# A change to a kernel

A Trainium2 kernel in Tile. Each change is traced through the code before it is run; then its result is given, and at the end why.

## The inputs

From the reference program:

~~~python
kernel_name = 'mk_recurrent_d2_jaxref_r8_6fe09d'
~~~

The reference program's inputs, by name, type and shape:

~~~text
L0_attn_x: float32 [2, 512, 256]
L0_attn_norm_scale: float32 [256]
L0_attn_in_proj_w: float32 [256, 1284]
L0_attn_conv_weight: float32 [4, 512]
L0_attn_conv_bias: float32 [512]
L0_attn_A_log: float32 [4]
L0_attn_dt_bias: float32 [4]
L0_attn_D: float32 [512]
L0_attn_out_proj_w: float32 [512, 256]
L0_ffn_gate_w: float32 [8, 256]
L0_ffn_fc1_w: float32 [8, 704, 256]
L0_ffn_fc2_w: float32 [8, 704, 256]
L0_ffn_proj_w: float32 [8, 256, 704]
L1_attn_Wq: float32 [2048, 256]
L1_attn_Wk: float32 [512, 256]
L1_attn_Wv: float32 [512, 256]
L1_attn_Wo: float32 [256, 2048]
L1_ffn_gamma: float32 [256]
L1_ffn_beta: float32 [256]
L1_ffn_weight: float32 [256, 256]
L1_ffn_bias: float32 [256]
L1_ffn_alpha: float32 [256]
~~~

## The kernel

This version passes the check below. Parts that the changes do not touch are left out, as marked.

~~~python
from contextlib import ExitStack
import concourse.bass as bass
import concourse.tile as tile
from concourse import mybir
from concourse._compat import with_exitstack
from concourse.masks import make_identity
F32 = mybir.dt.float32
AF = mybir.ActivationFunctionType
ALU = mybir.AluOpType
AX = mybir.AxisListType
P = 128
B, T, C = 2, 512, 256
NT = B * T // P
TPB = T // P
KC = C // P
DI, NH = 512, 4
E, I = 8, 704
OWN = 2 * P
REST = 32
RPB = P // REST
RESTS = 2 * (B * T - OWN) // REST
BLK = 2 * E + RESTS // RPB
MANY = 3
PIECE = 512
PIECES = 9
WID1 = 4 * PIECE + 2 * 384
# ... lines 27 to 33 stand in the diff
_at = 0
for _n, _w in (
    ("norm", KC), ("convw", 16), ("convb", NH), ("D", NH), ("gamma", KC), ("beta", KC),
    ("alog", NH), ("dtb", NH), ("fbias", C), ("falpha", C),
):
    SM[_n] = (_at, _w)
    _at += _w
SMALL = _at
SOON = SM["fbias"][0]
@with_exitstack
def fused_kernel(
    ctx: ExitStack,
    tc: tile.TileContext,
    x: bass.AP,
    small: bass.AP,
    in_w: bass.AP,
    out_w: bass.AP,
    gate_w: bass.AP,
    moe: bass.AP,
    wq: bass.AP,
    wk: bass.AP,
    wv: bass.AP,
    wo: bass.AP,
    ffn_w: bass.AP,
    rope: bass.AP,
    out: bass.AP,
):
    nc = tc.nc
    V, S, G, PE = nc.vector, nc.scalar, nc.gpsimd, nc.tensor
    const = ctx.enter_context(tc.tile_pool(name="const", bufs=1))
    stat = ctx.enter_context(tc.tile_pool(name="stat", bufs=2))
    mem = ctx.enter_context(tc.tile_pool(name="mem", bufs=1))
    mctx, wctx = ExitStack(), ExitStack()
    mw = mctx.enter_context(tc.tile_pool(name="mwork", bufs=2))
    ep = wctx.enter_context(tc.tile_pool(name="experts", bufs=2, side="right"))
    rp = wctx.enter_context(tc.tile_pool(name="router", bufs=1, side="right"))
    dram = ctx.enter_context(tc.tile_pool(name="dram", bufs=1, space=bass.MemoryType.DRAM))
    pctx = ExitStack()
    psum = pctx.enter_context(tc.tile_pool(name="psum", bufs=4, space=bass.MemoryType.PSUM))
    def bank_a():
        return psum.tile([P, 512], F32, tag="A", name="bank_a")
    def bank_b():
        return psum.tile([P, 512], F32, tag="B", name="bank_b")
    later, turns, written = [], [0], [0] * 8
    def bank(width=512):
        if not later:
            return bank_b()
# ... lines 81 to 85 left out
    x_sb = mem.tile([P, NT, C], F32, tag="x", name="x_sb")
    for t in range(NT):
        (nc.sync, nc.scalar)[t % 2].dma_start(x_sb[:, t, :], xv[:, t, :])
    sm = const.tile([P, SMALL], F32, tag="small", name="sm")
    nc.sync.dma_start(sm[:, :SOON], small[:, :SOON])
    w_z = mem.tile([P, KC, DI], F32, tag="w_z", name="w_z")
    w_in = mem.tile([P, KC, in_w.shape[1] - DI], F32, tag="w_in", name="w_in")
    for k in range(KC):
        nc.sync.dma_start(w_in[:, k, :], in_w[k * P : (k + 1) * P, DI:])
    def par(name):
        a, w = SM[name]
        return sm[:, a : a + w]
    gw = const.tile([P, KC, QUARTER], F32, tag="gw", name="gw")
    nc.gpsimd.memset(gw, 0.0)
    nc.sync.dma_start(gw[:, :, :E], gate_w.rearrange("(k p) e -> p k e", p=P))
    for k in range(KC):
        nc.sync.dma_start(w_z[:, k, :], in_w[k * P : (k + 1) * P, :DI])
    nc.sync.dma_start(sm[:, SOON:], small[:, SOON:])
    eps = {1e-5: const.tile([P, 1], F32, tag="eps", name="eps")}
    G.memset(eps[1e-5], 1e-5)
    warm = const.tile([P, 1], F32, tag="warm", name="warm")
    S.activation(warm, eps[1e-5], AF.Sqrt)
    ident = const.tile([P, P], F32, tag="ident", name="ident")
    make_identity(nc, ident)
    ones = const.tile([P, P], F32, tag="ones", name="ones")
    G.memset(ones, 1.0)
    upper = const.tile([P, P], F32, tag="upper", name="upper")
    G.memset(upper, 1.0)
    G.affine_select(out=upper, in_=upper, compare_op=ALU.is_ge, fill=0.0, base=0,
                    pattern=[[1, P]], channel_multiplier=-1)
    negm = const.tile([P, P], F32, tag="negm", name="negm")
    G.memset(negm, 0.0)
    G.affine_select(out=negm, in_=negm, compare_op=ALU.is_ge, fill=NEG, base=0,
                    pattern=[[1, P]], channel_multiplier=-1)
    cmask = const.tile([P, 2, T], F32, tag="cmask", name="cmask")
    G.memset(cmask, 0.0)
    for o, part, base in ((0, slice(0, P), 0), (1, slice(0, P // 2), P // 2),
                          (1, slice(P // 2, P), 0)):
        G.affine_select(out=cmask[part, o, T - P :], in_=cmask[part, o, T - P :],
                        compare_op=ALU.is_ge, fill=NEG, base=base, pattern=[[-1, P]],
                        channel_multiplier=1)
    thr = const.tile([P, RESTS // 2], F32, tag="thr", name="thr")
    G.iota(thr, [[REST, RESTS // 2]], base=OWN, channel_multiplier=0,
           allow_small_or_imprecise_dtypes=True)
    blk = const.tile([P, BLK], F32, tag="blk", name="blk")
# ... lines 131 to 138 stand in the diff
    G.iota(beyond, [[-OWN, E]], base=(E - 1) * OWN, channel_multiplier=0,
           allow_small_or_imprecise_dtypes=True)
    rest = const.tile([P, RESTS], F32, tag="rest", name="rest")
    G.iota(rest, [[1, RESTS]], base=0, channel_multiplier=0, allow_small_or_imprecise_dtypes=True)
    prow = const.tile([P, PIECES], F32, tag="prow", name="prow")
    G.iota(prow, [[E * P, PIECES]], base=0, channel_multiplier=1,
           allow_small_or_imprecise_dtypes=True)
    rows = dram.tile([B * T, C], F32, tag="rows", name="rows")
    chosen = dram.tile([2 * B * T, C], F32, tag="chosen", name="chosen")
    first = const.tile([P, NT, E], F32, tag="first", name="first")
    for e in range(E):
        G.memset(first[:, :, e : e + 1], float(E - e))
    def root(var, e, name):
        n = var.shape[1]
        r = stat.tile([P, n], F32, tag="rs_r", bufs=4, name=f"{name}_r")
        S.activation(r, var, AF.Sqrt, bias=eps[e])
        v = stat.tile([P, n], F32, tag="rs_v", name=f"{name}_v")
        V.tensor_scalar(v, var, e, None, ALU.add)
        return r, v, name
    def roots(mv, name):
        var = mv[:, :, 1]
        v = stat.tile([P, 2 * TPB], F32, tag="rs_v2", name=f"{name}_v")
        V.tensor_scalar(v[:, :TPB], var, 1e-5, None, ALU.add)
        V.tensor_scalar(v[:, TPB:], var, 1.0 + 1e-6, 1e-11, ALU.mult, ALU.add)
        r = stat.tile([P, 2 * TPB], F32, tag="rs_r2", name=f"{name}_r")
        S.activation(r, v, AF.Sqrt)
        return r, v, name
    def rooted(rv):
        r, v, name = rv
        V.reciprocal(r, r)
        a = stat.tile([P, r.shape[1]], F32, tag=f"rs_a{r.shape[1]}", name=f"{name}_a")
        V.tensor_tensor(a, r, r, ALU.mult)
        V.tensor_tensor(a, a, v, ALU.mult)
        V.tensor_scalar(a, a, -0.5, 1.5, ALU.mult, ALU.add)
        V.tensor_tensor(r, r, a, ALU.mult)
        return r
    def moments(src, t, mv, name):
        st = stat.tile([P, 6], F32, tag="bn", name=f"{name}_bn{t}")
        V.bn_stats(st, src[:, t, :])
        V.bn_aggr(mv[:, t % mv.shape[1], :], st)
    def moments_of(b, name):
        return stat.tile([P, TPB, 2], F32, tag="mv", name=f"{name}_mv{b}")
# ... lines 181 to 190 left out
    def to_features(src, b, evacuate):
        for k in range(KC):
            ps = bank() if later else bank_a()
            for i in range(TPB):
                PE.transpose(ps[:, i * P : (i + 1) * P],
                             src[:, b * TPB + i, k * P : (k + 1) * P], ident)
            evacuate(k, ps)
    def batch(b):
        return slice(b * T, (b + 1) * T)
    w_out = mem.tile([P, NH, C], F32, tag="w_out", name="w_out")
    xn = mem.tile([P, NT, C], F32, tag="xn", name="xn")
    xT = mem.tile([P, KC, B * T], F32, tag="xT", name="xT")
    hn = mem.tile([P, NT, C], F32, tag="s0", name="hn")
    hT = [mem.tile([P, KC, T], F32, tag=f"hT{b}", name=f"hT{b}") for b in range(B)]
    gT = [mem.tile([P, NH, T], F32, tag=f"gT{b}", name=f"gT{b}") for b in range(B)]
    BC = mem.tile([P, 2, B * T], F32, tag="BC", name="BC")
# ... lines 207 to 209 left out
    def features(b, col, ps):
        for k in range(KC):
            w = w_z[:, k, col : col + P] if col < DI else w_in[:, k, col - DI : col - DI + P]
            PE.matmul(ps, lhsT=w, rhs=hT[b][:, k, :],
# ... lines 214 to 220 left out
    def routed(b):
# ... lines 222 to 224 left out
        to_features(xn, b, lambda k, ps: S.copy(xT[:, k, batch(b)], ps))
# ... lines 226 to 229 left out
    def narrow(weights, source):
        ps = bank_b()
        for g in range(GROUPS):
            for k in range(KC):
                PE.matmul(ps[g * QUARTER : (g + 1) * QUARTER, : 2 * P], lhsT=weights(k),
                          rhs=source(g, k), start=(k == 0), stop=(k == KC - 1))
        return ps
    def by_token(sb):
        ps = bank_b()
        for j in range(2):
            PE.transpose(ps[:, j * P : (j + 1) * P], sb[:, j * P : (j + 1) * P], ident)
# ... lines 241 to 243 left out
    def routed(b):
# ... lines 245 to 247 left out
        to_features(xn, b, lambda k, ps: S.copy(xT[:, k, batch(b)], ps))
# ... lines 249 to 251 left out
    def rt(name, shape, dtype=F32):
        return rp.tile([P, *shape], dtype, tag=name, name=name)
    def over(ap, *shape):
        return ap.to_broadcast([P, *shape])
    r = rt("r", [NT, E])
    chosen_by = rt("chosen_by", [2, NT, E])
    def top(n):
        name = str(n + 1)
        m = rt(f"m_{name}", [NT])
        V.tensor_reduce(m, r, AX.X, ALU.max)
        oh = chosen_by[:, n]
        V.tensor_tensor(oh, r, over(m.unsqueeze(2), NT, E), ALU.is_equal)
        V.tensor_tensor(oh, oh, first, ALU.mult)
        f = rt(f"f_{name}", [NT])
        V.tensor_reduce(f, oh, AX.X, ALU.max)
        V.tensor_tensor(oh, oh, over(f.unsqueeze(2), NT, E), ALU.is_equal)
        return m, oh
    sums = [rt(f"sums{i}", [4 + NT + 1, E]) for i in range(2)]
    for a in sums:
        G.memset(a, 0.0)
    both = rt("both", [1 + NT + 1, E])
    G.memset(both, 0.0)
    counted = NT * E, (NT + 1) * E
    nrest = [rt(f"nrest{i}", [4 + E]) for i in range(2)]
    for a in nrest:
        G.memset(a, 0.0)
    def wide(name, t):
        return mw.tile([P, NH, P], F32, tag=name, name=f"{name}{t}")
    def lent(tag, name, *shape):
        n = 1
        for d in shape:
            n *= d
        flat = mw.tile([P, NH, P], F32, tag=tag, name=name).rearrange("p h n -> p (h n)")[:, :n]
        if len(shape) == 1:
            return flat
        names = "abc"[: len(shape)]
        return flat.rearrange(f"p ({' '.join(names)}) -> p {' '.join(names)}",
                              **dict(zip(names, shape)))
    weights, by_expert = {}, moe.rearrange("(n e p) c -> e p n c", n=PIECES, p=P)
    def weights_of(e):
        w = ep.tile([P, WID1], F32, tag="w", name=f"w{e}")
        nc.sync.dma_start(w[:, : 4 * PIECE].rearrange("p (n c) -> p n c", n=4), by_expert[e, :, :4])
        nc.sync.dma_start(w[:, 4 * PIECE :].rearrange("p (n c) -> p n c", n=2),
                          by_expert[e, :, 4:6, :384])
        weights[e] = [w]
    def last_weights_of(e):
        wp = ep.tile([P, WID2], F32, tag="wp", name=f"wp{e}", bufs=1)
        nc.sync.dma_start(wp.rearrange("p (n c) -> p n c", n=3), by_expert[e, :, 6:])
        weights[e].append(wp)
    s0 = mem.tile([P, NT, C], F32, tag="s0", name="s0")
    ssmT = [mem.tile([P, NH, T], F32, tag=f"ssmT{b}", name=f"ssmT{b}") for b in range(B)]
    BT, CT = BC[:, 0, :], BC[:, 1, :]
    Btok = mem.tile([P, NT, P], F32, tag="Btok", name="Btok")
    dtr = mem.tile([P, NT, NH], F32, tag="dtr", name="dtr")
    pads = {}
    def conv_in(b, h):
        ps = features(b, DI + h * P, bank_b())
        pad = mw.tile([P, T + 3], F32, tag="pad", name=f"pad{b}_{h}", bufs=NH)
# ... lines 310 to 312 left out
    def convolved(b, h):
        pad = pads.pop((b, h))
        cv = mw.tile([P, T], F32, tag="cv", name=f"cv{b}_{h}")
# ... lines 316 to 322 left out
    def states_by_token(b):
        ps = bank_b()
        for i in range(TPB):
            t = b * TPB + i
            PE.transpose(ps[:, i * P : (i + 1) * P], BT[:, t * P : (t + 1) * P], ident)
        S.copy(Btok[:, b * TPB : (b + 1) * TPB, :].rearrange("p t n -> p (t n)"), ps)
    def small_tile(name):
        return mem.tile([P, NT * NH], F32, tag=name, name=name)
# ... lines 331 to 333 left out
    ab = mem.tile([P, NH], F32, tag="ab", name="ab")
    la = mem.tile([P, NT, NH], F32, tag="la", name="la")
    cum = mem.tile([P, NT, NH], F32, tag="cum", name="cum")
    def softplus(steps=[]):
        def all_steps():
            V.tensor_scalar(wq_, ea, 2.0, None, ALU.add)
            yield
            V.reciprocal(wq_, wq_)
            yield
            V.tensor_tensor(wq_, wq_, ea, ALU.mult)
            yield
            V.tensor_tensor(w2, wq_, wq_, ALU.mult)
            yield
            V.tensor_scalar(gg, w2, 1.0 / 15.0, None, ALU.mult)
            yield
            for n in (13, 11, 9, 7, 5, 3):
                V.scalar_tensor_tensor(gg, gg, 1.0 / n, w2, ALU.add, ALU.mult)
                yield
            V.scalar_tensor_tensor(gg, gg, 1.0, wq_, ALU.add, ALU.mult)
            yield
            V.tensor_scalar(w2, z, 0.0, None, ALU.max)
            yield
            V.scalar_tensor_tensor(dt, gg, 2.0, w2, ALU.mult, ALU.add)
            yield
            V.scalar_tensor_tensor(la, dt3, -1.0, ab.unsqueeze(1).to_broadcast([P, NT, NH]),
                                   ALU.mult, ALU.mult)
        return all_steps()
    def running_sums():
        ps = bank_b()
        PE.matmul(ps[:, : NT * NH], lhsT=upper, rhs=la.rearrange("p t h -> p (t h)"),
# ... lines 364 to 368 left out
    def spread(b, i0):
        t = b * TPB + i0
        rl = wide("rl", t)
        V.tensor_tensor(rl, upper.unsqueeze(1).to_broadcast([P, NH, P]),
                        la[:, t, :].unsqueeze(2).to_broadcast([P, NH, P]), ALU.mult)
        parts[t] = rl
    def decays(b, i0):
        t = b * TPB + i0
        ti = slice(i0 * P, (i0 + 1) * P)
        cps = bank_b()
        cumb = heads(cps)
        PE.matmul(cps, lhsT=ones, rhs=parts[t].rearrange("p h n -> p (h n)"), start=True, stop=True)
        ec = wide("ec", t)
        S.activation(ec, cumb, AF.Exp)
        xps = bank_b()
        for h in range(NH):
            PE.transpose(xps[:, h * P : (h + 1) * P], ssmT[b][:, h, ti], ident)
        L = wide("L", t)
        for h in range(NH):
            V.scalar_tensor_tensor(L[:, h, :], cumb[:, h, :], cum[:, t, h : h + 1], negm,
                                   ALU.subtract, ALU.add)
        dte = mw.tile([P, NH], F32, tag="dte", name=f"dte{t}")
        V.tensor_tensor(dte, cumb[:, :, P - 1], cum[:, t, :], ALU.subtract)
        S.activation(L, L, AF.Exp)
        S.activation(dte, dte, AF.Exp)
        xdt = wide("xdt", t)
        V.tensor_tensor(xdt, heads(xps), dt3[:, t, :].unsqueeze(2).to_broadcast([P, NH, P]),
                        ALU.mult)
        parts[t] = ec, L, xdt, dte
    def weighed(b, i0):
        t = b * TPB + i0
        tk = slice(t * P, (t + 1) * P)
        ec, L, xdt, dte = parts[t]
        cb = bank_b()
        PE.matmul(cb[:, :P], lhsT=BT[:, tk], rhs=CT[:, tk], start=True, stop=True)
        V.tensor_tensor(L, cb[:, :P].unsqueeze(1).to_broadcast([P, NH, P]), L, ALU.mult)
        cs = xe = None
        if i0 < TPB - 1:
            xe = wide("xe", t)
            V.tensor_tensor(xe, xdt, dte.unsqueeze(2).to_broadcast([P, NH, P]), ALU.mult)
        if i0 > 0:
            cs = wide("cs", t)
            V.tensor_tensor(cs, CT[:, tk].unsqueeze(1).to_broadcast([P, NH, P]), ec, ALU.mult)
        parts[t] = (ec, L, xdt, cs, xe)
    def outputs(b, i0):
        t = b * TPB + i0
        ec, L, xdt, cs, xe = parts[t]
        state = states[b]
        if xe is not None:
            sps = bank_b()
            PE.matmul(sps, lhsT=Btok[:, t, :], rhs=xe.rearrange("p h n -> p (h n)"),
                      start=True, stop=True)
            new = mw.tile([P, NH, P], F32, tag=f"state{b}", name=f"state{t}")
# ... lines 422 to 428 left out
        yps = bank_b()
        for h in range(NH):
            y = yps[:, h * P : (h + 1) * P]
            PE.matmul(y, lhsT=xdt[:, h, :], rhs=L[:, h, :], start=True, stop=state is None)
            if state is not None:
                PE.matmul(y, lhsT=state[:, h, :], rhs=cs[:, h, :], start=False, stop=True)
        parts[t] = yps
    held = []
    def passed(b, i0):
        t = b * TPB + i0
        ti = slice(i0 * P, (i0 + 1) * P)
        if b and not held:
            held.append(mem.tile([P, NH, T], F32, tag="xT", name="held"))
# ... lines 442 to 449 left out
    def projected_out(b, i0):
        ops = bank_b()
        for h in range(NH):
            PE.matmul(ops[:, :C], lhsT=parts[b * TPB + i0][:, h, :], rhs=w_out[:, h, :],
# ... lines 454 to 458 left out
    def rows_of(buf, src, at):
        G.indirect_dma_start(out=buf, out_offset=None, in_=src[:, :],
# ... lines 461 to 464 left out
    def returned(n, ps, name):
        o = ep.tile([P, C], F32, tag="o", name=f"o{name}")
        S.mul(o, ps, wt[:, n : n + 1])
        G.indirect_dma_start(out=chosen[:, :],
# ... lines 469 to 471 left out
    def gathered(e):
        xgs = [ep.tile([P, C], F32, tag=f"xg{i}", name=f"xg{e}_{i}", bufs=1) for i in halves_of]
# ... lines 474 to 476 left out
    def turned(e, xgs):
        ps = bank_a()
        for k in range(KC):
            for i in halves_of:
                a = k * OWN + i * P
                PE.transpose(ps[:, a : a + P], xgs[i][:, k * P : (k + 1) * P], ident)
# ... lines 483 to 485 left out
    def chunk_at(f, m, k):
        if m < 4:
            return (2 * f + k) * PIECE + m * P
        return 4 * PIECE + k * 384 + (0, 2)[f] * P if m == 4 else 4 * PIECE + k * 384 + P
    def hidden(hid, w, xgT, groups, name):
        def into(*chunks):
            ps = bank_a()
            for i, (f, m) in enumerate(chunks):
                for k in range(KC):
                    a = chunk_at(f, m, k)
                    PE.matmul(ps[:, i * OWN : (i + 1) * OWN], lhsT=w[:, a : a + P],
# ... lines 497 to 499 left out
        for m in groups:
            to = ep.tile([P, 2 * OWN], F32, tag="hid", name=f"hid{name}_{m}", bufs=4)
            hid.append(to)
            one = into((0, m), (0, m + 1))
            S.activation(to, one, AF.Silu)
            if m < 4:
                two = into((1, m), (1, m + 1))
                V.tensor_tensor(to, to, two, ALU.mult)
            else:
                two = into((1, m))
                V.tensor_tensor(to[: P // 2, OWN:], to[: P // 2, OWN:], one[P // 2 :, OWN:],
                                ALU.mult)
                V.tensor_tensor(to[:, :OWN], to[:, :OWN], two[:, :OWN], ALU.mult)
    def project(e, ws, hid):
        wp = ws[1]
        for i in halves_of:
            ps = bank_a()
            for j in range(6):
                a = j % 2 * OWN + i * P
                PE.matmul(ps[:, :C], lhsT=hid[j // 2][:, a : a + P], rhs=wp[:, j * C : (j + 1) * C],
                          start=(j == 0), stop=(j == 5))
            returned(2 * e + i, ps[:, :C], f"{e}_{i}")
    def within(b, i0):
        outputs(b, i0)
        passed(b, i0)
        if b == 0:
            gated(b, i0)
    def out_of(b, i0):
        projected_out(b, i0)
        scanned(b, i0)
    xgs, xgTs, hids = {}, {}, {}
    def expert_slots(e):
        xgs[e] = gathered(e)
    def expert_turned(e):
        xgTs[e] = turned(e, xgs.pop(e))
    def expert_hidden(e, *groups):
        hidden(hids.setdefault(e, []), weights[e][0], xgTs[e], groups, e)
    def expert_end(e):
        project(e, weights[e], hids.pop(e))
    def rests(q):
        n, held_by = 2 * E + q, {}
        def quarter(g):
            return slice(g * REST, (g + 1) * REST)
# ... lines 543 to 556 stand in the diff
        xgT = lent("state0", f"xgTr{q}", KC * P)
        V.tensor_copy(xgT, ps[:, : KC * P])
        hq = lent("yg", f"hr{q}_0", PIECE), lent("yg", f"hr{q}_1", I - PIECE)
        hqT = [mw.tile([P, T + 3], F32, tag="pad", name=f"hrT{q}_{i}", bufs=NH) for i in range(2)]
        G.memset(hqT[1][I % P :, P : 2 * P], 0.0)
        yield
        for f, width in ((0, PIECE), (1, PIECE), (2, 384)):
            ps = bank_b()
            for k in range(KC):
                buf = held_by.pop(2 * f + k)
                for g in range(RPB):
# ... lines 568 to 574 stand in the diff
                V.tensor_tensor(hq[0], hq[0], ps, ALU.mult)
            else:
                S.activation(hq[1], ps[:, : I - PIECE], AF.Silu)
                for a, b, w in ((0, 2 * P, P), (P, P + P // 2, P // 2)):
                    V.tensor_tensor(hq[1][:, a : a + w], hq[1][:, a : a + w], ps[:, b : b + w],
                                    ALU.mult)
            yield
        for a, b in ((0, 4), (4, 6)):
            ps = bank_b()
            for j in range(a, b):
                w, at = min(P, I - j * P), (j - a) * P
                PE.transpose(ps[:w, at : at + P], hq[j // 4][:, at : at + w], ident)
            if a == 0:
                V.tensor_copy(hqT[0][:, : 4 * P], ps)
            else:
                V.tensor_copy(hqT[1][:, :P], ps[:, :P])
                V.tensor_copy(hqT[1][: I % P, P : 2 * P], ps[: I % P, P : 2 * P])
        yield
        ps = bank_b()
        for i in range(6, PIECES):
            buf = held_by.pop(i)
            for j in range(2 * (i - 6), 2 * (i - 6) + 2):
                for g in range(RPB):
                    at = j % 4 * P + g * REST
                    PE.matmul(ps[quarter(g), :C], lhsT=hqT[j // 4][:, at : at + REST],
                              rhs=buf[:, g, j % 2 * C : (j % 2 + 1) * C],
                              start=(j == 0), stop=(j == 5))
            load(i + 2)
            if i + 1 < PIECES:
                yield
        returned(n, ps[:, :C], f"r{q}")
    def early_weights():
        w_k = mem.tile([P, KC, KV * HD], F32, tag="hT0", name="w_k")
        nc.sync.dma_start(w_k, wk.rearrange("(k p) n -> p k n", p=P))
        rw = mem.tile([P, 2 * T + KC * C], F32, tag="w_in", name="rw")
        nc.sync.dma_start(rw[:, : 2 * T].rearrange("p (n t) -> p n t", n=2), rope)
        nc.sync.dma_start(rw[:, 2 * T :].rearrange("p (o c) -> p o c", o=KC),
                          ffn_w.rearrange("(o p) c -> p o c", p=P))
# ... lines 613 to 618 stand in the diff
        begun = roots(mv[0], "ln00")
        moments(x_sb, TPB, mv[1], "ln0")
        r0 = rooted(begun)
        normed(hn, x_sb, range(TPB), mv[0], r0[:, TPB:])
        scaled(0)
        for t in range(TPB + 1, NT):
            moments(x_sb, t, mv[1], "ln0")
        begun = roots(mv[1], "ln01")
        normed(xn, x_sb, range(TPB), mv[0], r0)
        r1 = rooted(begun)
        normed(xn, x_sb, range(TPB, NT), mv[1], r1)
        normed(hn, x_sb, range(TPB, NT), mv[1], r1[:, TPB:])
        states_in(0, 0)
        states_in(0, 1)
        routed(0)
        routed(1)
        weights_of(0)
        last_weights_of(0)
        nc.sync.dma_start(w_out, out_w.rearrange("(h p) c -> p h c", p=P))
        weights_of(1)
        conv_in(0, 0)
        ps = narrow(lambda k: gw[:, k, :],
                    lambda g, k: xT[:, k, g * 2 * P : (g + 1) * 2 * P])
        lg = lent("rl", "lg", 2 * P)
        V.tensor_copy(lg, ps[:, : 2 * P])
        V.tensor_copy(in_pairs(r), by_token(lg)[..., :E])
        scaled(1)
        m1, oh1 = top(0)
        V.scalar_tensor_tensor(r, oh1, -3.0e38, r, ALU.mult, ALU.add)
        m2, oh2 = top(1)
        V.tensor_tensor(both[:, 1 : 1 + NT], oh1, oh2, ALU.add)
        ran = slice(4, 4 + NT)
        V.tensor_tensor(sums[0][:, ran], both[:, 1 : 1 + NT], both[:, :NT], ALU.add)
        V.tensor_tensor(sums[1][:, ran], sums[0][:, ran], sums[0][:, 2 : 2 + NT], ALU.add)
        V.tensor_tensor(sums[0][:, ran], sums[1][:, ran], sums[1][:, :NT], ALU.add)
        V.tensor_tensor(m2, m2, m1, ALU.subtract)
        conv_in(0, 1)
        ps = narrow(lambda k: w_in[:, k, o_dt - DI : o_dt - DI + QUARTER],
                    lambda g, k: hT[g // 2][:, k, g % 2 * 2 * P : (g % 2 + 1) * 2 * P])
        dts = lent("L", "dts", 2 * P)
        S.copy(dts, ps[:, : 2 * P])
        states_by_token(0)
        dps = by_token(dts)
        V.tensor_tensor(in_pairs(dtr), dps[..., :NH],
                        par("dtb").unsqueeze(1).unsqueeze(1).to_broadcast([P, GROUPS, 2, NH]),
                        ALU.add)
        ps = bank_b()
        PE.matmul(ps[:, : counted[1]], lhsT=upper, rhs=both[:, 1:].rearrange("p t e -> p (t e)"),
                  start=True, stop=False)
        PE.matmul(ps[:, : counted[1]], lhsT=ones,
                  rhs=sums[0][:, 3 : 4 + NT].rearrange("p t e -> p (t e)"),
                  start=False, stop=True)
        S.activation(m2, m2, AF.Exp)
        S.activation(ab, par("alog"), AF.Exp)
        S.activation(ea, z, AF.Abs)
        S.activation(ea, ea, AF.Exp, scale=-1.0)
        states_in(1, 0)
        rank = rt("rank", [NT, E])
        V.tensor_tensor(rank.rearrange("p t e -> p (t e)"), ps[:, : counted[0]],
                        both[:, 1 : 1 + NT].rearrange("p t e -> p (t e)"), ALU.subtract)
        over_thr = lent("xe", "over_thr", E, RESTS // 2)
        V.tensor_tensor(over_thr, over(ps[:, counted[0] : counted[1]].unsqueeze(2), E, RESTS // 2),
                        over(thr.unsqueeze(1), E, RESTS // 2), ALU.is_gt)
        V.tensor_reduce(nrest[0][:, 4:], over_thr, AX.X, ALU.add)
        V.tensor_tensor(nrest[1][:, 4:], nrest[0][:, 4:], nrest[0][:, 3 : 3 + E], ALU.add)
        V.tensor_tensor(nrest[0][:, 4:], nrest[1][:, 4:], nrest[1][:, 2 : 2 + E], ALU.add)
        V.tensor_tensor(nrest[1][:, 4:], nrest[0][:, 4:], nrest[0][:, :E], ALU.add)
        ends, to_rest = nrest[1][:, 4:], rt("to_rest", [E])
        V.scalar_tensor_tensor(to_rest, nrest[1][:, 3 : 3 + E], float(REST), beyond, ALU.mult, ALU.add)
        at = rt("at", [NT, E])
        V.scalar_tensor_tensor(at, rank, float(OWN), over(to_rest.unsqueeze(1), NT, E),
                               ALU.is_ge, ALU.mult)
        V.tensor_tensor(rank, rank, over(begin.unsqueeze(1), NT, E), ALU.add)
        V.tensor_tensor(at, at, rank, ALU.add)
        ohp = rt("ohp", [2, NT, E])
        V.tensor_tensor(ohp, chosen_by, over(at.unsqueeze(1), 2, NT, E), ALU.mult)
        sl, bl = rt("sl", [2 * NT]), rt("bl", [2 * NT])
        V.tensor_reduce(sl, ohp.rearrange("p n t e -> p (n t) e"), AX.X, ALU.add)
        V.tensor_scalar(bl, sl, 1.0 / P, (1.0 - P) / (2 * P), ALU.mult, ALU.add)
        V.tensor_scalar(bl, bl, ROUND, None, ALU.add)
        V.tensor_scalar(bl, bl, ROUND, None, ALU.subtract)
        V.scalar_tensor_tensor(sl, bl, -float(P), sl, ALU.mult, ALU.add)
        states_in(1, 1)
        conv_in(0, 2)
# ... lines 703 to 738 stand in the diff
        V.tensor_scalar(tok, tokf, 0.0, None, ALU.max)
        expert_slots(0)
        res = rt("res", [BLK])
# ... lines 742 to 749 stand in the diff
        gates(0, (1,))
        running_sums()
        gates(0, (2,))
        expert_turned(0)
        expert_slots(1)
        spread(0, 0)
        gates(0, (3,))
        count = rt("count", [1], mybir.dt.int32)
        V.tensor_copy(count, ends[:, E - 1 : E])
        convolved(0, 1)
        expert_hidden(0, 0)
        convolved(0, 2)
        expert_hidden(0, 2)
        expert_turned(1)
# ... lines 764 to 769 stand in the diff
        expert_end(0)
        last_weights_of(1)
        weights_of(2)
        weighed(0, 0)
        decays(0, 1)
        expert_hidden(1, 2)
        expert_turned(2)
        expert_slots(3)
        weighed(0, 1)
        within(0, 0)
        spread(0, 2)
        expert_hidden(1, 4)
        expert_hidden(2, 0)
        within(0, 1)
        decays(0, 2)
        expert_end(1)
        last_weights_of(2)
        weights_of(3)
        out_of(0, 0)
        weighed(0, 2)
        spread(0, 3)
        expert_hidden(2, 2)
        expert_turned(3)
        expert_slots(4)
        within(0, 2)
        expert_hidden(2, 4)
        decays(0, 3)
        out_of(0, 1)
        expert_hidden(3, 0)
        weighed(0, 3)
        expert_end(2)
        last_weights_of(3)
        weights_of(4)
        out_of(0, 2)
        conv_in(1, 0)
        within(0, 3)
        expert_hidden(3, 2)
        expert_turned(4)
        expert_slots(5)
        convolved(1, 0)
# ... lines 810 to 826 stand in the diff
        convolved(1, 2)
        w_k, cs_t, w_f = early_weights()
        expert_end(3)
        last_weights_of(4)
        weights_of(5)
        convolved(1, 3)
        spread(1, 0)
        expert_hidden(4, 2)
        decays(1, 0)
        expert_turned(5)
        expert_slots(6)
        expert_hidden(4, 4)
        next(few)
        weighed(1, 0)
        spread(1, 1)
        expert_hidden(5, 0)
        within(1, 0)
        expert_end(4)
        last_weights_of(5)
        weights_of(6)
        decays(1, 1)
        expert_hidden(5, 2)
        next(few)
        weighed(1, 1)
        expert_turned(6)
        expert_slots(7)
        expert_hidden(5, 4)
        within(1, 1)
        spread(1, 2)
        expert_hidden(6, 0)
        decays(1, 2)
        expert_end(5)
        last_weights_of(6)
        weights_of(7)
        next(few)
        weighed(1, 2)
        expert_hidden(6, 2)
        expert_turned(7)
        spread(1, 3)
# ... lines 866 to 873 stand in the diff
        next(few)
        weighed(1, 3)
        expert_hidden(7, 4)
        for _ in few:
            pass
    tc.no_sync_barrier()
    tc.mark_branch_hint_location("more", 0, engines=[mybir.EngineType.PE])
    expert_end(7)
    used = nc.values_load(count[0:1, 0:1], min_val=0, max_val=RESTS,
                          skip_runtime_bounds_check_because="a sum of ceilings of shares of 2 B T")
    def more(some):
        for q in some:
            for _ in rests(q):
                pass
    with tc.If(used > RPB, label="more"):
        more(range(1, MANY))
        with tc.If(used > MANY * RPB):
            more(range(MANY, RESTS // RPB))
    wctx.close()
    aw = ctx.enter_context(tc.tile_pool(name="awork", bufs=2, side="right"))
    w_q = aw.tile([P, KC, PAIRS * P], F32, tag="w_q", name="w_q", bufs=1)
    x1 = x_sb
    def fetched(b):
        y1 = aw.tile([P, TPB, C], F32, tag=f"pr{b}", name=f"y1_{b}")
        by_tile = chosen.rearrange("(s p) c -> p s c", p=P)
        for t in range(b * TPB, (b + 1) * TPB, 2):
            nc.sync.dma_start(xn[:, t : t + 2, :], by_tile[:, t : t + 2, :])
            (nc.sync if b else nc.scalar).dma_start(y1[:, t % TPB : t % TPB + 2, :], by_tile[:, NT + t : NT + t + 2, :])
        return y1
    def activated(b, y1):
        for i in range(TPB):
            y = xn[:, b * TPB + i, :]
            G.tensor_tensor(y, y, y1[:, i, :], ALU.add)
            S.activation(y, y, AF.Silu)
    def residual(t, mv):
        y = xn[:, t, :]
        V.tensor_tensor(y, y, s0[:, t, :], ALU.mult)
        V.tensor_tensor(x1[:, t, :], y, x_sb[:, t, :], ALU.add)
        moments(x1, t, mv, "ln1")
    x1T = mem.tile([P, KC, B * T], F32, tag="xT", name="x1T")
    def normed1(b, mv):
        normed(xn, x1, range(b * TPB, (b + 1) * TPB), mv, rooted(root(mv[:, :, 1], 1e-5, f"ln1{b}")))
    def features1(b):
        to_features(xn, b, lambda k, ps: S.copy(x1T[:, k, batch(b)], ps))
    def signs_of_weights():
        nmean = stat.tile([P, KC], F32, tag="nmean", name="nmean")
        V.tensor_reduce(nmean, w_f, AX.X, ALU.add)
# ... lines 921 to 923 left out
    def weights_of_signs():
        wsT = mem.tile([P, KC, C], F32, tag="w_out", name="wsT")
        for k in range(KC):
            ps = bank(C)
            for o in range(KC):
                PE.transpose(ps[:, o * P : (o + 1) * P], w_f[:, o, k * P : (k + 1) * P], ident)
            S.copy(wsT[:, k, :], ps[:, :C])
        return wsT
    def gate(t, aT, wsT, g1):
        ps = bank(C)
        i = t % TPB
        for k in range(KC):
            PE.matmul(ps[:, :C], lhsT=aT[:, k, i * P : (i + 1) * P], rhs=wsT[:, k, :],
# ... lines 937 to 940 left out
    def rotated(dst, ps, scale, name, between=None):
# ... lines 942 to 948 left out
    def projected(w, n, b):
        ps = bank()
        for k in range(KC):
            PE.matmul(ps, lhsT=w[:, k, n * P : (n + 1) * P], rhs=x1T[:, k, batch(b)],
# ... lines 953 to 955 left out
    def key(b, m):
        if m == 0:
            kT[b] = mem.tile([P, KV // 2, T], F32, tag=f"gT{b}", name=f"kT{b}")
        rotated(kT[b][:, m, :], projected(w_k, m, b), HD**-0.5, f"k{b}_{m}")
    def value(b, i):
        if i == 0:
            v_sb[b] = mem.tile([P, TPB, KV * HD], F32, tag=f"ssmT{b}", name=f"v{b}")
        t = b * TPB + i
        ps = bank()
        for k in range(KC):
            PE.matmul(ps, lhsT=x1T[:, k, t * P : (t + 1) * P], rhs=late_weights[0][:, k, :],
# ... lines 967 to 976 left out
    def query(b, c, between=None):
        q = aw.tile([P, T], F32, tag="q", name=f"q{b}_{c}")
        rotated(q, projected(w_q, c, b), 1.0, f"q{b}_{c}", between)
        return q
    last = TPB - 1
    def scores(b, c, q):
        m = c // 4
        w = dict(
            nmax=[aw.tile([P, TPB], F32, tag=f"nmax{hh}", name=f"nmax{b}_{c}_{hh}")
                  for hh in range(2)],
            den=aw.tile([P, 2, last], F32, tag="den0", name=f"den{b}_{c}_0"),
            den3=aw.tile([P, 2], F32, tag="den1", name=f"den{b}_{c}_1"),
            pr=[aw.tile([P, PACK], F32, tag=f"pr{hh}", name=f"pr{b}_{c}_{hh}")
                for hh in range(2)],
            ps={})
        for tiles in ((0, 1), (2,), (3,)):
            ready = written[turns[0] % 8], written[(turns[0] + 1) % 8]
            pss = [bank(sum(i + 1 for i in tiles) * P) for _ in range(2)]
            for i in tiles:
                a = sum((k + 1) * P for k in tiles if k < i)
                cols = slice(a, a + (i + 1) * P)
                w["ps"][i] = [p[:, cols] for p in pss]
                for part in range(2):
                    to = slice(part * HD, (part + 1) * HD)
                    for hh in range(2):
                        half = slice(hh * HD, (hh + 1) * HD)
                        n = 2 * i + (part ^ (i & 1))
                        full = (n + 1) * HD if ready[hh] >= cols.stop else (i + 1) * P
                        PE.matmul(pss[hh][to, a : a + full], lhsT=q[half, n * HD : (n + 1) * HD],
                                  rhs=kT[b][half, m, :full], start=True, stop=True)
        return w
    def span(i):
        return slice(row_at[i], row_at[i] + (i + 1) * P)
# ... lines 1010 to 1026 left out
    def transposes_begun(b, c):
        return [late.tile([P, PACK], F32, tag="pt", name=f"pt{b}_{c}_{hh}", bufs=3)
                for hh in range(2)]
    def transposed(pts, pr, n):
        for hh in range(2):
            ps = bank(widths[n])
            for (j, i), (bk, col) in place.items():
                if bk == n:
                    at = row_at[i] + j * P
                    PE.transpose(ps[:, col : col + P], pr[hh][:, at : at + P], ident)
            S.copy(pts[hh][:, bank_at[n] : bank_at[n] + widths[n]], ps[:, : widths[n]])
    def values(b, c, pts):
        pv = bank()
        for j in range(TPB):
# ... lines 1041 to 1043 left out
            for hh in range(2):
                g = 2 * (c // 4) + hh
                PE.matmul(pv[hh * HD : (hh + 1) * HD, j * P :],
# ... lines 1047 to 1050 left out
    def summed(ps, b, i, pairs):
        for c in pairs:
            PE.matmul(ps[:, :C], lhsT=oTs[b][:, c, i * P : (i + 1) * P],
# ... lines 1054 to 1062 left out
    def query_weights(n):
        at = slice(n * half_q, (n + 1) * half_q)
        nc.sync.dma_start(w_q[:, :, at], wq.rearrange("(k p) n -> p k n", p=P)[:, :, at])
    tc.no_sync_barrier()
    with tc.manual_schedule():
# ... lines 1068 to 1076 left out
        w_v = mem.tile([P, KC, KV * HD], F32, tag="hT1", name="w_v")
        nc.scalar.dma_start(w_v, wv.rearrange("(k p) n -> p k n", p=P))
        late_weights.append(w_v)
# ... lines 1080 to 1088 left out
        y1s.append(fetched(1))
# ... lines 1090 to 1095 left out
        mvs.append(moments_of(1, "ln1"))
# ... lines 1097 to 1100 left out
    psum2 = ctx.enter_context(
        tc.tile_pool(name="late_psum", bufs=1, space=bass.MemoryType.PSUM))
    later += [psum2.tile([P, 512], F32, tag=f"bank{i}", name=f"bank{i}") for i in range(8)]
    made, oTs = {}, {}
    def signs_in(b):
        mv = stat.tile([P, TPB, 2], F32, tag="mv2", name=f"ln2_mv{b}")
        for i in range(TPB):
            st = stat.tile([P, 6], F32, tag="bn", name=f"ln2_bn{b}_{i}")
# ... lines 1109 to 1118 left out
    def signs_of(b):
        aT = mem.tile([P, KC, T], F32, tag="Btok", name=f"aT{b}")
# ... lines 1121 to 1124 left out
    def gates1(*ts):
        if "g1" not in made:
            made["g1"] = mem.tile([P, NT, C], F32, tag="s0", name="g1")
        for t in ts:
            gate(t, made["aT"], made["wsT"], made["g1"])
    def projection_weights():
        made["w_o"] = []
        wv_o = wo.rearrange("(n p) c -> p n c", p=P)
        for i, tag in enumerate(("xn", "BC")):
            half = mem.tile([P, PAIRS // 2, C], F32, tag=tag, name=f"w_o{i}")
            nc.sync.dma_start(half, wv_o[:, i * PAIRS // 2 : (i + 1) * PAIRS // 2, :])
            made["w_o"].append(half)
# ... lines 1137 to 1170 left out
    with tc.manual_schedule():
        prev = done = None
        for n, (b, c) in enumerate(work):
# ... lines 1174 to 1182 left out
            def between():
                V.reciprocal(w["den"], w["den"])
# ... lines 1185 to 1188 left out
            for hh in range(2):
                for i in range(last):
                    normalised(w, i, hh, G)
# ... lines 1192 to 1204 left out
            V.reciprocal(w["den3"], w["den3"])
# ... lines 1206 to 1218 left out
        pss = [bank(C) for _ in range(2)]
# ... lines 1220 to 1233 left out
def kernel(**inputs):
# ... lines 1235 to 1257 left out
        at, w = SM[name]
        small[:, at : at + w] = v
    f1, f2 = (a[f"L0_ffn_{n}_w"].transpose(0, 2, 1) for n in ("fc1", "fc2"))
    front = PIECE + P
    mixed = np.concatenate((f1[..., PIECE:front], f1[..., front:], f2[..., front:],
                            f2[..., PIECE:front]), axis=2)
    moe = np.zeros((PIECES, E, P, PIECE), np.float32)
    for n, w in enumerate((f1, f2, mixed)):
        w = w[..., :PIECE].reshape(E, KC, P, -1).transpose(1, 0, 2, 3)
# ... lines 1267 to 1269 left out
    moe[6:] = proj.reshape(E, 3, 2, P, C).transpose(1, 0, 3, 2, 4).reshape(3, E, P, PIECE)
# ... lines 1271 to 1282 left out
    arrays = {
# ... lines 1284 to 1288 left out
        "moe": moe.reshape(PIECES * E * P, PIECE),
# ... lines 1290 to 1297 left out
    args = [
        nc.dram_tensor(f"in_{n}", v.shape, mybir.dt.from_np(v.dtype), kind="ExternalInput").ap()
        for n, v in arrays.items()
    ]
    args.append(nc.dram_tensor("out_x", (B * T, C), F32, kind="ExternalOutput").ap())
# ... lines 1303 to 1306 left out
~~~

## The check

Each version is built for the chip and then run in the instruction-level simulator with its race detector on. The run must end, and the outputs must be finite and agree with the reference within bounds. A version can fail by a data race, a semaphore race, a deadlock, NaN or inf, wrong values, a read of memory that it has not written, or a refusal by the build. The simulator fills memory that was never written with NaN and refuses most reads of bytes that still belong to an earlier tile. Tile gives a tile its slot at its first write; tiles of one tag take their slots in the order in which the code first writes them, while other ready work may be reordered; a deadlock over slots is found when the kernel is built.

## Change 1, to the kernel above

~~~diff
--- before.py
+++ after.py
@@ -27,7 +27,7 @@
 WID2 = 6 * C
 BIG = 4096.0
 ROUND = 12582912.0
-QUARTER = 32
+QUARTER, HALF = 32, 64
 PAIRS, KV, HD = 16, 8, 64
 NEG = -1.0e30
 SM = {}
@@ -131,8 +131,9 @@
     G.iota(blk, [[1, BLK]], base=0, channel_multiplier=0, allow_small_or_imprecise_dtypes=True)
     slot = const.tile([P, P], F32, tag="slot", name="slot")
     G.iota(slot, [[1, P]], base=0, channel_multiplier=0, allow_small_or_imprecise_dtypes=True)
-    token = const.tile([P, 2 * NT], F32, tag="token", name="token")
-    G.iota(token, [[P, 2 * NT]], base=1, channel_multiplier=1, allow_small_or_imprecise_dtypes=True)
+    told = const.tile([P, 2, NT, 2], F32, tag="told", name="told")
+    G.iota(told.rearrange("p n t m -> p (n t) m")[:, :, 0], [[P, 2 * NT]], base=1,
+           channel_multiplier=1, allow_small_or_imprecise_dtypes=True)
     begin = const.tile([P, E], F32, tag="begin", name="begin")
     G.iota(begin, [[OWN, E]], base=0, channel_multiplier=0, allow_small_or_imprecise_dtypes=True)
     beyond = const.tile([P, E], F32, tag="beyond", name="beyond")
@@ -543,14 +544,19 @@
         def load(i):
             if i >= PIECES:
                 return
-            buf = mem.tile([P, RPB, PIECE], F32, tag=("gT0", "ssmT0")[i % 2], name=f"piece{q}_{i}")
+            tag = "xT" if q == i == 0 else ("ssmT0", "gT0")[i % 2]
+            buf = mem.tile([P, RPB, PIECE], F32, tag=tag, name=f"piece{q}_{i}")
             for g in range(RPB):
                 rows_of(buf[:, g, :], moe, wrow[:, RPB * q + g, i : i + 1])
             held_by[i] = buf
+        load(0)
+        if q == 0:
+            yield
         xg = lent("state0", f"xgr{q}", C)
         slots(n, xg)
-        load(0)
         load(1)
+        if q == 0:
+            load(2)
         ps = bank_b()
         for k in range(KC):
             PE.transpose(ps[:, k * P : (k + 1) * P], xg[:, k * P : (k + 1) * P], ident)
@@ -568,7 +574,8 @@
                     PE.matmul(ps[quarter(g), :width],
                               lhsT=xgT[:, k * P + g * REST : k * P + (g + 1) * REST],
                               rhs=buf[:, g, :width], start=(k == 0), stop=(k == KC - 1))
-                load(2 * f + k + 2)
+                if q + f + k > 0:
+                    load(2 * f + k + 2)
             if f == 0:
                 S.activation(hq[0], ps, AF.Silu)
             elif f == 1:
@@ -613,6 +620,9 @@
         return (w_k, rw[:, : 2 * T].rearrange("p (n t) -> p n t", n=2),
                 rw[:, 2 * T :].rearrange("p (o c) -> p o c", o=KC))
     with tc.manual_schedule():
+        ps = bank_b()
+        for _ in range(14):
+            PE.matmul(ps[:, :P], lhsT=ident, rhs=ident, start=True, stop=True)
         mv = [moments_of(b, "ln0") for b in range(B)]
         for t in range(TPB):
             moments(x_sb, t, mv[0], "ln0")
@@ -703,36 +713,45 @@
         conv_in(0, 3)
         states_by_token(1)
         ohb = lent("ec", "ohb", 2 * NT, BLK)
-        vals = [lent("cs", f"vals{n}", NT, 2, BLK) for n in range(2)]
+        vals = [lent("cs", f"vals{n}", NT, HALF) for n in range(2)]
+        ohs = {}
+        for c, n in ((0, 0), (0, 1), (1, 0), (1, 1)):
+            ohs[n, c] = mw.tile([P, TPB, P], F32, tag=("rl", "L")[n], name=f"ohs{n}_{c}")
+        def slots_of(n, c):
+            some = sl[:, n * NT + c * TPB : n * NT + (c + 1) * TPB]
+            V.tensor_tensor(ohs[n, c], over(slot.unsqueeze(1), TPB, P),
+                              over(some.unsqueeze(2), TPB, P), ALU.is_equal)
+        for n in range(2):
+            G.memset(vals[n][:, :, 2 * BLK :], 0.0)
         V.tensor_tensor(ohb, over(blk.unsqueeze(1), 2 * NT, BLK), over(bl.unsqueeze(2), 2 * NT, BLK),
                         ALU.is_equal)
-        p12 = rt("p12", [2, NT])
-        V.tensor_scalar(p12[:, 0], m2, 1.0, None, ALU.add)
-        V.reciprocal(p12[:, 0], p12[:, 0])
-        V.tensor_tensor(p12[:, 1], m2, p12[:, 0], ALU.mult)
+        V.tensor_scalar(told[:, 0, :, 1], m2, 1.0, None, ALU.add)
+        V.reciprocal(told[:, 0, :, 1], told[:, 0, :, 1])
+        V.tensor_tensor(told[:, 1, :, 1], m2, told[:, 0, :, 1], ALU.mult)
         for n in range(2):
-            some = slice(n * NT, (n + 1) * NT)
-            V.tensor_tensor(vals[n][:, :, 0], ohb[:, some],
-                            over(token[:, some].unsqueeze(2), NT, BLK), ALU.mult)
-            V.tensor_tensor(vals[n][:, :, 1], ohb[:, some], over(p12[:, n].unsqueeze(2), NT, BLK),
-                            ALU.mult)
-            ohss = []
-            for c in range(n * NT, (n + 1) * NT, TPB):
-                ohs = mw.tile([P, TPB, P], F32, tag=("rl", "L")[c // TPB % 2], name=f"ohs{c}")
-                V.tensor_tensor(ohs, over(slot.unsqueeze(1), TPB, P),
-                                over(sl[:, c : c + TPB].unsqueeze(2), TPB, P), ALU.is_equal)
-                ohss.append((c, ohs))
-            if n == 0:
-                tab = bank_b()
-            for c, ohs in ohss:
-                for i in range(TPB):
-                    PE.matmul(tab[:, : 2 * BLK], lhsT=ohs[:, i, :],
-                              rhs=vals[n][:, c % NT + i].rearrange("p m n -> p (m n)"),
-                              start=(c + i == 0), stop=(c + i == 2 * NT - 1))
+            V.tensor_tensor(vals[n][:, :, : 2 * BLK].rearrange("p t (m n) -> p t m n", m=2),
+                            ohb[:, n * NT : (n + 1) * NT].unsqueeze(2).to_broadcast(
+                                [P, NT, 2, BLK]),
+                            told[:, n].unsqueeze(3).to_broadcast([P, NT, 2, BLK]), ALU.mult)
+            slots_of(n, 0)
+        for n in range(2):
+            slots_of(n, 1)
+        ps = bank_b()
+        for t in range(NT):
+            for n in range(2):
+                PE.matmul(ps[n * HALF : (n + 1) * HALF, :P], lhsT=vals[n][:, t, :],
+                          rhs=ohs[n, t // TPB][:, t % TPB, :], start=(t == 0), stop=(t == NT - 1))
         plus = softplus()
         for _ in range(6):
             next(plus)
+        by_block = lent("xdt", "by_block", P)
+        V.tensor_copy(by_block, ps[:, :P])
         gates(0, (0,))
+        ps = bank_b()
+        PE.transpose(ps[:, :P], by_block, ident)
+        tab = rt("tab", [2 * BLK])
+        V.tensor_copy(tab, ps[:, : 2 * BLK])
+        V.tensor_tensor(tab, tab, ps[:, HALF : HALF + 2 * BLK], ALU.add)
         tokf, tok = rt("tokf", [BLK]), rt("tok", [BLK], mybir.dt.int32)
         V.tensor_scalar(tokf, tab[:, :BLK], float(B * T), -float(B * T), ALU.is_gt, ALU.mult)
         V.scalar_tensor_tensor(tokf, tab[:, :BLK], -1.0, tokf, ALU.add, ALU.add)
@@ -742,8 +761,7 @@
         V.tensor_scalar(res, tab[:, :BLK], 0.0, BIG, ALU.is_equal, ALU.mult)
         dest = rt("dest", [BLK], mybir.dt.int32)
         V.scalar_tensor_tensor(dest, tab[:, :BLK], -1.0, res, ALU.add, ALU.add)
-        wt = rt("wt", [BLK])
-        V.tensor_copy(wt, tab[:, BLK : 2 * BLK])
+        wt = tab[:, BLK:]
         for _ in plus:
             pass
         convolved(0, 0)
@@ -764,6 +782,16 @@
         convolved(0, 3)
         expert_hidden(0, 4)
         expert_slots(2)
+        past, er = lent("xdt", "past", RESTS, E), rt("er", [RESTS])
+        V.tensor_tensor(past, over(rest.unsqueeze(2), RESTS, E), over(ends.unsqueeze(1), RESTS, E),
+                        ALU.is_ge)
+        V.tensor_reduce(er, past, AX.X, ALU.add)
+        V.tensor_scalar(er, er, float(E - 1), float(P), ALU.min, ALU.mult)
+        wrow = rt("wrow", [RESTS, PIECES], mybir.dt.int32)
+        V.tensor_tensor(wrow, over(er.unsqueeze(2), RESTS, PIECES),
+                        over(prow.unsqueeze(1), RESTS, PIECES), ALU.add)
+        few = rests(0)
+        next(few)
         expert_hidden(1, 0)
         decays(0, 0)
         spread(0, 1)
@@ -810,17 +838,8 @@
         conv_in(1, 1)
         expert_hidden(3, 4)
         out_of(0, 3)
+        next(few)
         convolved(1, 1)
-        past, er = lent("xdt", "past", RESTS, E), rt("er", [RESTS])
-        V.tensor_tensor(past, over(rest.unsqueeze(2), RESTS, E), over(ends.unsqueeze(1), RESTS, E),
-                        ALU.is_ge)
-        V.tensor_reduce(er, past, AX.X, ALU.add)
-        V.tensor_scalar(er, er, float(E - 1), float(P), ALU.min, ALU.mult)
-        wrow = rt("wrow", [RESTS, PIECES], mybir.dt.int32)
-        V.tensor_tensor(wrow, over(er.unsqueeze(2), RESTS, PIECES),
-                        over(prow.unsqueeze(1), RESTS, PIECES), ALU.add)
-        few = rests(0)
-        next(few)
         expert_hidden(4, 0)
         conv_in(1, 2)
         conv_in(1, 3)
@@ -866,8 +885,8 @@
         expert_hidden(6, 4)
         next(few)
         expert_hidden(7, 0)
+        expert_end(6)
         next(few)
-        expert_end(6)
         last_weights_of(7)
         decays(1, 3)
         expert_hidden(7, 2)
~~~

### Trace

1. Hunks in order.
 - Constant `HALF = 64`.
 - `token` becomes `told` [P,2,NT,2]; iota fills its plane 0.
 - `rests`: piece tags become xT, ssmT0 and gT0; `load(0)` is hoisted, with an extra yield when q is 0; an extra `load(2)`; one load is skipped.
 - 14 matmuls of `ident` into a B bank.
 - Slot table: new `vals` (tag cs), `ohs` (rl, L), `by_block` (xdt), `tab` (router), two B banks.
 - `wt` becomes a view of `tab`.
 - `past`, `er`, `wrow` and the start of `few` move earlier.
 - Second `next(few)` moves ahead of `convolved(1, 1)`.
 - `expert_end(6)` moves ahead of a `next(few)`.

2. Sizes. RESTS = 2*(1024-256)/32 = 48, RPB = 4, BLK = 16+12 = 28, so 2*BLK = 56 <= 64. `vals` uses 8*64 = 512 floats, exactly one lent tile. `ohb` uses 16*28 = 448, `past` 48*8 = 384. `told` adds 16 floats; `tab` (56) replaces `wt` (28) and `p12` (16). Space growth is tiny.

3. Who writes `told`? The iota on `"p n t m -> p (n t) m"[:, :, 0]` has step 2 and count 16, giving 1 + 128*i + p: the old token values. Plane 1 comes from `told[:, 0, :, 1]` = m2+1, its reciprocal in place, then `told[:, 1, :, 1]`. All precede the product that reads `told[:, n]`, on V in order with Tile's semaphores.

4. The product has shape [P,8,2,28]. The output steps are 64, 28, 1; ohb's are 28, 0, 1; told's are 2, 1, 0. That is three free dimensions each, which fits the 3-D patterns the Trainium skill gives for the tensor-tensor layout. Value m=0 is token and m=1 is weight, the old column order.

5. Could NaN remain in `vals`? Columns 0..55 come from the product and 56..63 from `G.memset(vals[n][:, :, 2 * BLK :], 0.0)`. All 64 are written before the matmuls.

6. `ohs` slots: first writes run (0,0) rl, (1,0) L, (0,1) rl, (1,1) L. Two live tiles per tag in two slots; the earlier `lg` and `dts` have been read by `by_token`. The next rl user is `spread(0, 0)` and the next L user `decays(0, 0)`, both after the table matmuls. No slot cycle.

7. Matmuls: n=0 writes partitions 0..63, n=1 partitions 64..127 of the same bank, interleaved, each with start at t=0. Does the second start clear the first sum? By the Trainium skill (PSUM), a start clears only the bank's written quadrants: 0-1 against 2-3. They are disjoint, so both survive. First trip t=0 uses `ohs[n,0][:,0]`, t=3 uses [:,3], t=4 uses `ohs[n,1][:,0]`, t=7 `ohs[n,1][:,3]`; `slots_of` takes sl columns n*8+c*4 onward, so token tile t matches `vals[n][:, t, :]`. Both column tiles use the full row range, so no row-tile clash arises.

8. The result has rows (m, block) and columns slot. `by_block` copies all 128x128 finite values; the transpose yields slot rows, with choice 0 in columns 0..63 and choice 1 in 64..127. `tab` = ps[:, :56] copied, then plus ps[:, 64:120]. The add has one PSUM input, which is legal for VectorE. Each (slot, block) has one owner, so the sum equals the old accumulated value; empties stay exactly 0. `wt = tab[:, BLK:]` has 28 columns, and `tab` is only read afterwards. The intervening `gates` comes after the bank was read.

9. Warm-up matmuls: `ident` is written by `make_identity` earlier. Every one starts a fresh group and nobody reads the bank; TensorE completes matmuls in order, and the bank is released afterwards. Harmless.

10. `past` and `wrow`: `ends`, `rest`, `prow` all exist at the new point, and `ends` is final. xdt order becomes by_block, past, xdt(0), xdt(1): each predecessor has been read before its slot returns.

11. Stages of `rests(0)`. #1: load(0). #2: slots, load(1), load(2), xgT, pad memset. #3: f=0. #4: f=1. #5: f=2. #6: transposes. #7-#9: pieces 6, 7, 8. Calls: #1 before `expert_hidden(1, 0)`, #2 after `out_of(0, 3)`, #3 after `expert_hidden(4, 4)`, #4 after (5,2), #5 after weights_of(7), #6 after (6,4), #7 after expert_end(6), #8 after (7,2), #9 in the for loop. The count fits.

12. Does piece 0 collide in tag xT (bufs 1)? Old `xT` is last read by the router's `narrow`, long before #1. Both tiles hold 2048 floats. The next xT tile is `held`, first made in `passed(1, 0)` inside `within(1, 0)`. Piece 0 is consumed at #3, which precedes `weighed(1, 0)` and that call. The release exists before the write, so no slot deadlock.

13. Other pieces: 1 gT0, 2 ssmT0, 3 gT0 (loaded after 1 was multiplied, at f=0,k=1 since 0+0+1>0), 4 ssmT0 after 2, 5 gT0 after 3, then 6, 7, 8 alternate. With q=0,f=0,k=0 the load is skipped because load(2) ran already: no double load or missing piece. For q=1 the sum is 1, so load(2) runs. Last trip: load(8) at i=6, load(9) returns.

14. Are gT0 and ssmT0 free at #2? The printed readers, `decays(0,3)` and `within(0,3)` with `gated`, both come before. The bodies of `passed` and `gated` are left out; any batch 0 call still precedes #2. Tag state0: states[0] is last used in `outputs(0, 3)`, also before.

15. Pads, 4 slots: order (1,0), (1,1), hqT1, (1,2), (1,3). Now (1,1) is still live at the hqT1 memset; that makes two live, and at conv_in(1,3) three. Slots suffice. hq's yg tiles are first written at #3 and #5.

16. `expert_end(6)` earlier: its hid tiles and wp are complete, and `last_weights_of(7)` still follows it.

17. Weighing: the riskiest new access is piece 0 in xT against `held`; the #3 call before `within(1, 0)` closes it. The two groups in one bank are closed by disjoint quadrants. No fault was found, so the forecast is a pass, with residual doubt in the left-out bodies.

Verdict before the run: it passes the check (chance of passing: 88 in 100).

### Result

The version passed the check.

## Why change 1 passed

A near version deadlocked:

~~~text
DeadlockException: Deadlock detected!
Tile state1_846 (needed by I-847, InstTensorScalarPtr from kernel.py::427) is waiting for a slot of tag 'state0' of pool 'mwork' (bufs=2); all of that tag's slots are held by state0_804, xgr0_661.
Tile bank_b_915 (needed by I-916, InstMatmult from kernel.py::454) is waiting for a slot of tag 'B' of pool 'psum' (bufs=4); all of that tag's slots are held by bank_b_844, bank_b_851, bank_b_866, bank_b_870.
Tile wp3_1060 (needed by I-1061, InstDMACopy from kernel.py::300) is waiting for a slot of tag 'wp' of pool 'experts' (bufs=1); all of that tag's slots are held by wp2_910.
[cut]
~~~

From that version to this one:

~~~diff
--- before.py
+++ after.py
@@ -550,9 +550,9 @@
                 rows_of(buf[:, g, :], moe, wrow[:, RPB * q + g, i : i + 1])
             held_by[i] = buf
-        xg = lent("state0", f"xgr{q}", C)
-        slots(n, xg)
         load(0)
         if q == 0:
             yield
+        xg = lent("state0", f"xgr{q}", C)
+        slots(n, xg)
         load(1)
         if q == 0:
~~~

The tightest place is tag `state0`, with two slots. In batch 0, `outputs` writes a new state for i0 = 0, 1 and 2, and `rests(0)` takes `xgr0` and `xgTr0` from the same tag. The first `next(few)` stands before `expert_hidden(1, 0)`, ahead of `within(0, 0)`. This version does only `load(0)` there. The line `if q == 0:` with its `yield` stands before `xg = lent("state0", f"xgr{q}", C)`, so `xgr0` is first written after `out_of(0, 3)`, when the batch 0 states have had their last printed uses.

The near version wrote `xgr0` before that yield. Its readers, the transposes, stayed behind the yield, after `out_of(0, 3)`. The message shows both slots held, by `state0_804` and `xgr0_661`, while `state1_846` waits. `outputs(0, 1)` still uses `state0_804`, and the reader that would free `xgr0_661` comes later in the manual schedule. The waits for `B` and `wp` are likely followers of this one.

The deciding rule, from the code and the message: in a manual schedule, a tile must not hold one of a tag's two slots across a yield when code before its reader needs that slot. The hoisted `load(0)` is safe because piece 0 uses `xT`, whose old contents were last read by the router, and is consumed at #3, before `held`, the next `xT` tile, is written.

On a chip. No chip run of this version is shown, and a pass in the simulator leaves that open.

The trace in hindsight. Step 14 decided it: "`states[0]` is last used in `outputs(0, 3)`, also before" is the fact that keeps tag `state0` free, resting on the stage placement in step 11. It is thin: it does not count the two slots against the three batch 0 states plus `xgr0` and `xgTr0`. Step 17 instead ranks piece 0 in `xT` as riskiest, while the near run shows that `state0` was the narrow place. Steps 14 and 17 leave doubt over the left-out bodies of `passed` and `gated`; the pass settles that they cause no build deadlock or checked fault here.

To carry over. When a generator stage is started earlier, list each tile it first writes before its yield, find the stage holding that tile's last reader, and count the other tiles of the same tag written in between against `bufs`.
